# A change to a kernel

A Trainium2 kernel in raw Bass. Each change is traced through the code before it is run; then its result is given, and at the end why.

## The inputs

From the reference program:

~~~python
kernel_name = 'mk_gnn_resnorm_d4_gnn_r8_40c523'
~~~

The reference program's inputs, by name, type and shape:

~~~text
x: float32 [6250, 96]
src: int32 [106250]
dst: int32 [106250]
edge_attr_96: float32 [106250, 96]
edge_weight: float32 [106250]
L0_gnn_Wq: float32 [96, 96]
L0_gnn_bq: float32 [96]
L0_gnn_Wk: float32 [96, 96]
L0_gnn_bk: float32 [96]
L0_gnn_We: float32 [96, 96]
L0_gnn_be: float32 [96]
L0_gnn_Wv: float32 [96, 96]
L0_gnn_bv: float32 [96]
L1_gnn_W_self1: float32 [96, 96]
L1_gnn_W_neigh1: float32 [96, 96]
L1_gnn_W_pool: float32 [96, 96]
L1_gnn_b_pool: float32 [96]
L1_gnn_W_self2: float32 [96, 96]
L1_gnn_W_neigh2: float32 [96, 96]
L1_gnn_g1: float32 [96]
L1_gnn_beta1: float32 [96]
L1_gnn_g2: float32 [96]
L1_gnn_beta2: float32 [96]
L2_gnn_weight: float32 [96, 96]
L2_gnn_bias: float32 [96]
L3_gnn_W: float32 [96, 96]
L3_gnn_bias: float32 [96]
L3_gnn_gamma: float32 [96]
L3_gnn_beta: float32 [96]
~~~

## The kernel

This version passes the check below. Parts that the changes do not touch are left out, as marked.

~~~python
from contextlib import ExitStack
import concourse.bass as bass
from concourse import mybir
P = 128
TQ = 4
QE = TQ * P
GQ = 4
GP = GQ // 2
GT = GQ * TQ
CT = 5
CN = CT * P
CB = 2
# ... lines 13 to 22 left out
I32 = mybir.dt.int32
AX_X = mybir.AxisListType.X
def node_tiles(n):
    body = CT * CB * P
# ... lines 27 to 31 left out
        self.sem, self.base = sem, base
def wait(eng, signal, value):
    if not isinstance(value, int) or value > 0:
        eng.wait_ge(signal.sem, value + signal.base)
def groups(eng, body, n):
    body(0, n == 1)
    if n > 2:
        with eng.Fori(1, n - 1) as i:
            body(i, False)
    if n > 1:
        body(n - 1, True)
def staged(eng, front, back, n, back_first=False):
    def body(i, last):
        for b in range(CB):
            c = i * CB + b
            if not back_first:
                front(c, b, i)
            if not isinstance(c, int) or c > 0:
                back(c - 1, (b - 1) % CB, i if b else i - 1)
            if back_first:
                front(c, b, i)
    groups(eng, body, n)
    back(n * CB - 1, CB - 1, n - 1)
class Steps:
    def __init__(self, eng, signal, base, pin):
        self.eng, self.sem, self.base, self.n, self.pin = eng, signal.sem, base + signal.base, 0, pin
    def did(self, ins):
        ins.then_inc(self.sem, 1)
        self.n += 1
    def settle(self, pinned=False):
        self.eng.wait_ge(self.sem, self.base + self.n)
        if pinned:
            self.eng.sem_inc(self.pin, 1)
def gnn_kernel(nc, N, E, dims, a):
    F = dims["F"]
    NT, ET = node_tiles(N), edge_tiles(E)
    NP, EP = NT * P, ET * P
    NQ, NG = ET // TQ, ET // GT
    NCH, NB = NT // CT, NT // CT // CB
    RP = ET // RJ
    D = F // HEADS
    KV, AGG, PAIR = 2 * F, F + HEADS, 2 * F
    HALF = CN // 2
    assert RP <= P and F % 32 == 0 and F + 1 <= P and NG >= 3 and NB >= 3 and N + P <= NP
    ctx = ExitStack()
    with ctx:
        def sb(name, shape, dt=F32):
            return ctx.enter_context(nc.sbuf_tensor(name, shape, dt))
        def sem(name):
            return ctx.enter_context(nc.semaphore(name))
# ... lines 82 to 89 left out
        rank_rows = dram("rank_rows", (NQ, QE), BF16)
        keep_rows = dram("keep_rows", (NQ, QE), BF16)
        carry_rows = dram("carry_rows", (NQ, QE))
        ident = sb("ident", [P, P])
# ... lines 94 to 99 stand in the diff
        x_nodes = sb("x_nodes", [P, NT, F])
        rank_col = sb("rank_col", [P, ET])
        weight_col = sb("weight_col", [P, ET])
        src_lo = sb("src_lo", [P, ET])
        src_hi = sb("src_hi", [P, ET])
# ... lines 105 to 110 stand in the diff
        w_pool = sb("w_pool", [F + 1, F])
        w_s1 = sb("w_s1", [F, F])
        w_s2 = sb("w_s2", [F, F])
# ... lines 114 to 117 left out
        bn_par = sb("bn_par", [F, 4])
        row_par = sb("row_par", [P, 3, F])
        src_idx = sb("src_idx", [P, GQ, TQ], I32)
# ... lines 121 to 127 stand in the diff
        pick = sb("pick", [P, 2, QE], BF16)
        same = sb("same", [P, 2, TQ, P])
# ... lines 130 to 136 stand in the diff
        got = sb("got", [P, CB, CT, KV])
        table = sb("table", [P, CB, CT, KV])
        q_parts = [got[:, b].bitcast(BF16)[:, :, 0:PARTS * F] for b in range(CB)]
        z_inv = sb("z_inv", [P, CT, HEADS])
        h_a = sb("h_a", [P, CT, F])
        h_b = sb("h_b", [P, CT, F])
# ... lines 143 to 158 left out
        has_in, no_in, r_mean, c_in, c_out, deg_in, tmp_a, tmp_b = (degree[:, n, :] for n in range(8))
        row_of_node = last_edge[:, 3, :]
        bank = [ctx.enter_context(nc.psum_tensor(f"bank{n}", [P, 512], F32)) for n in range(8)]
        W = RJ * P
        flat = wide[0:RP].rearrange("p a n -> p (a n)")
        edge_i = flat[:, 0:W].bitcast(I32)
        prev_i = flat[:, W:2 * W].bitcast(I32)
        carry_f = flat[:, W:2 * W]
# ... lines 167 to 173 stand in the diff
            return b[:, 0:CT * F].rearrange("p (j f) -> p j f", j=CT)
        made = sem("made")
        made_steps = sem("made_steps")
        ready = sem("ready")
        pin = sem("pin")
        held = sem("held")
        held_sp = sem("held_sp")
# ... lines 181 to 186 stand in the diff
        s_nodes = sem("s_nodes")
        prep = Signal(sem("prep"), 0)
        rows_out = sem("rows_out")
# ... lines 190 to 202 left out
        def shared(name, n, totals, slots=0):
            if name not in sems:
                sems[name] = [sem(f"{name}{b}" if slots else name) for b in range(max(slots, 1))]
            found = [Signal(x, sum(totals[:n])) for x in sems[name]]
            return found if slots else found[0]
        class Pass:
            def __init__(self, n):
                def each(name, total):
                    return shared(name, n, [total] * 4, GQ)
                def pairs(name, total):
                    return shared(name, n, [total] * 4, GP)
                self.idx_in = pairs("idx_in", NG * 16)
                self.rows_in = each("rows_in", NG * 16 * TQ)
                self.rank_in = pairs("rank_in", NG * 16)
# ... lines 217 to 224 stand in the diff
                    self.attr_in = shared("attr_in", 0, [0], GP)
                    self.win_in = shared("win_in", 0, [0], GQ)
                    self.pick_done = shared("pick_done", 0, [0])
                    self.q_done = shared("q_done", 0, [0])
                    self.prod_step = shared("prod_step", 0, [0])
                    self.prod_done = shared("prod_done", 0, [0])
                    self.score_step = shared("score_step", 0, [0])
                    self.clip_done = shared("clip_done", 0, [0])
                    self.exp_done = shared("exp_done", 0, [0])
                    self.msg_done = shared("msg_done", 0, [0])
                if n == 1:
                    self.keep_in = shared("keep_in", 0, [0], GP)
                    self.turn_done = shared("turn_done", 0, [0])
                    self.scan_done = shared("scan_done", 0, [0])
                    self.back_done = shared("back_done", 0, [0])
                    self.max_copied = shared("max_copied", 0, [0])
        class Phase:
            def __init__(self, n):
                def two(name, total, steps):
                    return shared(name, n, [NB * total * m for m in steps], CB)
# ... lines 245 to 252 stand in the diff
                self.dve_cols = one("dve_cols",                   (0, 0, 0, 1, 2, 0))
                self.used = one("used",                           (1, 1, 1, 1, 1, 1))
                self.x_done = one("x_done",                       (1, 1, 1, 1, 1, 1))
                self.pe = one("pe",                               (CT, 0, 0, 1, 0, 0))
                self.act = one("act",                             (CT, 0, 0, 1, 0, 1))
                self.turned = one("turned",                       (0, 1, 1, 0, 1, 0))
                self.cols = one("cols",                           (0, 1, 1, 1, 1, 0))
# ... lines 260 to 272 left out
        passes = [Pass(n) for n in range(4)]
        phases = {name: Phase(n) for n, name in enumerate(range(6))}
# ... lines 275 to 284 left out
        def load_window(eng, q, k, j):
            start = eng.value_load(starts[0:1, bass.ds(q * TQ + j, 1)], min_val=0, max_val=NP - P)
            eng.dma_start(q_win[:, k, j, :], q_table[bass.ds(start, P), :]).then_inc(passes[0].win_in[k].sem, 16)
        def load_rank(eng, s, g, h):
            eng.dma_start(rank_row[:, 2 * h:2 * h + 2, :], pair_row(rank_rows, g).to_broadcast([P, 2 * QE])).then_inc(s.rank_in[h].sem, 16)
        def edge_pass_sp(sp, n):
            s = passes[n]
            width = (AGG, PAIR, F, F)[n]
            def load_idx(g, h):
                sp.dma_start(src_idx[:, 2 * h:2 * h + 2, :], a["src_cols"][bass.ds(g * 2, 2)].rearrange("q p t -> p q t")).then_inc(s.idx_in[h].sem, 16)
            def load_carry(g, h):
                sp.dma_start(carry[P - 1:P, 2 * h:2 * h + 2, :], pair_row(carry_rows, g)).then_inc(s.carry_in[h].sem, 16)
            def load_keep(g, h):
                sp.dma_start(keep_row[:, 2 * h:2 * h + 2, :], pair_row(keep_rows, g).to_broadcast([F, 2 * QE])).then_inc(s.keep_in[h].sem, 16)
            def load_attr(g, h):
                sp.dma_start(attr[0:F, 2 * h:2 * h + 2, :], a["attr_cols"][:, bass.ds(g * (2 * QE), 2 * QE)]).then_inc(s.attr_in[h].sem, 16)
            def load_windows(g, h, m, windows):
                for j in range(windows):
                    load_window(sp, g * 2 + m, 2 * h + m, j)
            if n == 0:
                sp.wait_ge(s_first, 16)
                sp.wait_ge(rows_out, 48)
                for b in range(CB):
# ... lines 308 to 313 stand in the diff
                if n == 0:
                    load_attr(h, h)
                    for m in range(2):
# ... lines 317 to 319 left out
            if n == 0:
                sp.dma_start(weight_col[:], a["weight_cols"]).then_inc(s_nodes, 16)
                sp.dma_start(x_nodes[:], a["x_nodes"]).then_inc(s_nodes, 16)
            def body(i, last):
                for h in range(GP):
                    g = i * GP + h
                    if not last:
                        for m in range(2):
                            wait(sp, s.rows_in[2 * h + m], (i + 1) * 16 * TQ)
                        load_idx(g + GP, h)
                        if n == 0:
                            wait(sp, s.q_done, (g + 1) * 2)
                            sp.sem_inc(held_sp, 1)
                            load_attr(g + GP, h)
                            load_windows(g + GP, h, 0, WIN_SP)
                        if n == 0:
                            load_windows(g + GP, h, 1, WIN_SP)
                        else:
                            wait(sp, s.same_done, (g + 1) * 2)
                            sp.sem_inc(held_sp, 1)
                            load_rank(sp, s, g + GP, h)
                        if n == 1:
                            wait(sp, s.scan_done, (g + 1) * 2)
                            sp.sem_inc(held_sp, 1)
                            load_keep(g + GP, h)
                    wait(sp, s.copied, (g + 1) * 2 * TQ)
                    if not last:
                        sp.sem_inc(held_sp, 1)
                        load_carry(g + GP, h)
                    if n == 1:
                        wait(sp, s.max_copied, (g + 1) * 2)
                    sp.dma_start(pair_rows(sums[n], g), out_rows[:, 2 * h:2 * h + 2, :, 0:width].rearrange("p k j w -> p (k j) w")).then_inc(s.out[h].sem, 16)
            groups(sp, body, NG)
        def node_phase_sp(sp, n, out_table, width):
            ph = phases[n]
            def body(i, last):
                for b in range(CB):
                    c = i * CB + b
                    wait(sp, ph.table_done if n in (1, 4) else ph.x_done, c + 1)
                    dst = out_table[:, bass.ds(c * CT, CT), :] if n == 5 else rows_of(out_table, c)
                    sp.dma_start(dst, table[:, b, :, 0:width]).then_inc(ph.chunk_out[b].sem, 16)
            groups(sp, body, NB)
        @block.sync
        def _(sp):
# ... lines 364 to 370 left out
            def load_x(c, b):
                sp.dma_start(h_cols[0:F, b, :], a["x_cols"][:, bass.ds(c * CN, CN)]).then_inc(phases[0].x_in[b].sem, 16)
            for b in range(CB):
                load_x(b, b)
            sp.dma_start(src_lo[:].bitcast(I32).rearrange("p (g t) -> p g t", t=TQ), a["src_cols"].rearrange("g p t -> p g t")).then_inc(s_src, 16)
# ... lines 376 to 381 stand in the diff
                                (w_2, "L2_gnn_weight", "L2_gnn_bias"), (w_s1, "L1_gnn_W_self1", None),
                                (w_s2, "L1_gnn_W_self2", None), (w_n1, "L1_gnn_W_neigh1", None),
                                (w_n2, "L1_gnn_W_neigh2", None), (w_3, "L3_gnn_W", None)):
# ... lines 385 to 392 left out
                for m, v in enumerate(("L3_gnn_bias", "L3_gnn_gamma", "L3_gnn_beta")):
                    sp.dma_start(row_par[:, m, :], a[v].rearrange("(o f) -> o f", o=1).to_broadcast([P, F])).then_inc(s_weights, 16)
# ... lines 395 to 418 left out
            for b in range(CB):
                wait(sp, phases[5].chunk_out[b], 16 * NB)
        def gather(pool, out, src, idx, done):
            pool.indirect_dma_start(out, None, src, bass.IndirectOffsetOnAxis(ap=idx, axis=0)).then_inc(done, 16)
        def edge_pass_pool(pool, n):
# ... lines 424 to 427 left out
            def quad_gather(k):
                for j in range(TQ):
                    gather(pool, rows[:, k, j, 0:width], src, src_idx[:, k, j:j + 1], s.rows_in[k].sem)
            for b in range(CB):
                wait(pool, ph.chunk_out[b], (32 if n == 0 else 16) * NB)
# ... lines 433 to 435 left out
            def body(i, last):
                for k in range(GQ):
# ... lines 438 to 443 stand in the diff
                    quad_gather(k)
            groups(pool, body, NG - 1)
        def node_phase_pool(pool, n, width):
            ph = phases[n]
            at = {1: 0, 2: 1, 4: 2, 5: 3}[n]
            for h in range(GP):
                wait(pool, passes[at].out[h], 16 * NG)
            def body(i, last):
                for b in range(CB):
                    wait(pool, ph.idx_ready, i * CB + b + 1)
                    pool.sem_inc(held, 1)
                    for t in range(CT):
                        gather(pool, got[:, b, t, 0:width], sums[at], node_idx[:, b, t:t + 1], ph.got_in[b].sem)
            groups(pool, body, NB)
        @block.gpsimd
        def _(pool):
            pool.memset(ident[:], 0.0).then_inc(made_steps, 1)
# ... lines 461 to 463 left out
            pool.iota(iota_row[:], [[1, P]], base=0, channel_multiplier=0, allow_small_or_imprecise_dtypes=True).then_inc(made, 1)
# ... lines 465 to 468 left out
            edge_pass_pool(pool, 0)
            node_phase_pool(pool, 1, AGG)
# ... lines 471 to 479 stand in the diff
            pe.wait_ge(made, 4)
            pe.wait_ge(ready, 7)
            ph = phases[0]
            def qkv(i, last):
# ... lines 484 to 492 left out
            for j in range(RJ):
                tr = pe.transpose(bank[5 + j // 4][:, (j % 4) * P:(j % 4) * P + RP], rank_f[:, j * P:(j + 1) * P], ident[0:RP, 0:RP])
            tr.then_inc(ranks_turned, 1)
            def aggregate(s, q, i, k, n, between=None):
                width = AGG if n == 0 else F
                wait(pe, s.same_done, q + 1)
                if n == 0:
                    wait(pe, s.msg_done, q + 1)
                wait(pe, s.carry_in[k // 2], (i + 1) * 16)
                for j in range(TQ):
                    acc = bank[4 + j % 2][:, 0:width]
                    wait(pe, s.copied, q * TQ + j - 1)
                    values = msg[:, k % 2, j, :] if n == 0 else rows[:, k, j, 0:F]
                    pe.matmul(acc, same[:, k % 2, j, :], values, start=True, stop=False)
                    if between:
                        between(j)
                    wait(pe, s.copied, q * TQ + j)
                    pk, pj = (k, j - 1) if j else ((k - 1) % GQ, TQ - 1)
                    pe.matmul(acc, carry[:, k, j * P:(j + 1) * P], out_rows[:, pk, pj, 0:width],
                              start=False, stop=True).then_inc(s.agg_done.sem, 1)
# ... lines 513 to 515 left out
            def keep_clock(n):
                for _ in range(n):
                    pe.matmul(bank[7][:, 0:2 * P], zeros, zeros_row[:], start=False, stop=False, skip_group_check=True)
            def count_nodes(s, q, k):
                wait(pe, s.hot_done, q + 1)
                for j in range(TQ):
                    mm = pe.matmul(hist, hot_lo[:, k % 2, j, :], hot_hi[:, k % 2, j, :], start=False, stop=False, skip_group_check=True)
# ... lines 523 to 525 left out
            def factors(q, i, k, j):
# ... lines 527 to 532 left out
                for m in range(PARTS):
                    mm = pe.matmul(quad(bank[2 + k % 2], F)[:, j, :], pick[:, k % 2, j * P:(j + 1) * P],
# ... lines 535 to 558 left out
            def turn(b0, src, ph_sem=None):
                for t in range(CT):
                    tr = pe.transpose(bank[b0 + t // 4][0:F, (t % 4) * P:(t % 4 + 1) * P], src[:, t, :], ident[:])
# ... lines 562 to 567 left out
            def products1(c, b, i):
# ... lines 569 to 572 left out
                for m, w in enumerate((w_s1, w_s2)):
                    for h in range(2):
                        mm = pe.matmul(bank[3 + 2 * m + h][0:F, 0:HALF], w[:], cols[b][0:F, h * HALF:(h + 1) * HALF], start=True, stop=True)
# ... lines 576 to 579 left out
            def sage(i, last):
                for k in range(GQ):
# ... lines 582 to 584 left out
                    for j in range(TQ):
                        tr = pe.transpose(bank[k % 2][0:F, j * P:(j + 1) * P], rows[:, k, j, F:PAIR], ident[:])
                    tr.then_inc(s1.turn_done.sem, 1)
# ... lines 588 to 591 left out
                    for j in range(TQ):
                        tr = pe.transpose(quad(bank[2 + k % 2], F)[:, j, :], scanned[:, k % 2, j * P:(j + 1) * P], ident[0:F, 0:F])
                    tr.then_inc(s1.back_done.sem, 1)
            groups(pe, sage, NG)
            ph = phases[2]
            def turn2(c, b, i):
# ... lines 598 to 600 left out
                turn(2, h_b).then_inc(ph.turned.sem, 1)
            def products2(c, b, i):
                wait(pe, ph.cols, c + 1)
                wait(pe, ph.x_done, c)
                for m, w in enumerate((w_n1, w_n2)):
                    for h in range(2):
                        mm = pe.matmul(bank[4 + 2 * m + h][0:F, 0:HALF], w[:], cols[2 * b + m][0:F, h * HALF:(h + 1) * HALF], start=True, stop=True)
                mm.then_inc(ph.mult.sem, 1)
            pe.wait_ge(deg_done, 1)
            staged(pe, turn2, products2, NB, back_first=True)
            ph = phases[3]
            def nodes3(i, last):
                for b in range(CB):
                    c = i * CB + b
                    wait(pe, ph.h_done, c + 1)
                    wait(pe, ph.used, c - 1)
                    for t in range(CT):
# ... lines 618 to 636 stand in the diff
                    mm = pe.matmul(five(bank[2 + b])[:, t, :], cols[0][:, t * P:(t + 1) * P], w_2[:], start=True, stop=True)
                mm.then_inc(ph.mult.sem, 1)
            def products4_x(c, b, i):
                wait(pe, ph.x_done, c + 1)
                wait(pe, ph.cols_x, c)
                turn(4, x_new[:, b]).then_inc(ph.turned_x.sem, 1)
                wait(pe, ph.cols_x, c + 1)
                wait(pe, ph.table_done, c)
# ... lines 645 to 652 stand in the diff
            def qkv(i, last):
                for b in range(CB):
                    c = i * CB + b
                    wait(act, ph.used, c - 1)
                    wait(act, ph.chunk_out[b], i * 32)
                    for t in range(CT):
                        wait(act, ph.pe, c * CT + t + 1)
                        act.mul(whole[b][:, t, :], bank[t][:, 0:F], float(D) ** -0.5)
                        act.copy(table[:, b, t, :], bank[t][:, F:3 * F]).then_inc(ph.act.sem, 1)
            groups(act, qkv, NB)
            def copy_tile(s, q, i, k, j, width):
                wait(act, s.agg_done, q * TQ + j + 1)
                if j == 0:
                    wait(act, s.out[k // 2], i * 16)
                act.copy(out_rows[:, k, j, 0:width], bank[4 + j % 2][:, 0:width]).then_inc(s.copied.sem, 1)
            s0 = passes[0]
            act.wait_ge(s_first, 16)
            act.wait_ge(rows_out, 48)
            def attention(i, last):
                for k in range(GQ):
# ... lines 673 to 681 left out
                    for j in range(TQ):
                        if behind and j > 0:
                            copy_tile(s0, q - 1, pi, pk, j, AGG)
                        if j == 1 and k % 2 and not last:
                            wait(act, s0.same_done, q + 1)
# ... lines 687 to 698 left out
            def normalise(ph, out, src, c, second=False):
                m = 1 if second else 0
                wait(act, ph.scale_done_2 if second else ph.scale_done, c)
                for t in range(CT):
                    ins = act.activation(out[:, t, :], src[:, t, :], ACT.Identity, bias=shift[:, m, t:t + 1], scale=rdev[:, m, t:t + 1])
# ... lines 704 to 729 left out
            def plain(n):
                s = passes[n]
                def body(i, last):
                    for k in range(GQ):
                        q = i * GQ + k
                        for j in range(TQ):
                            copy_tile(s, q, i, k, j, F)
                        if n == 1:
                            wait(act, s.back_done, q + 1)
                            act.copy(out_rows[:, k, :, F:PAIR], quad(bank[2 + k % 2], F)).then_inc(s.max_copied.sem, 1)
                groups(act, body, NG)
# ... lines 741 to 744 left out
            def nodes2(i, last):
                for b in range(CB):
                    c = i * CB + b
                    wait(act, ph.turned, c + 1)
                    wait(act, ph.mult, c - 1)
# ... lines 750 to 753 left out
            act.activation(bn_a[:, 0:2], bn_mv[:, :, 1], ACT.Sqrt, bias=eps_z[0:F, 0:1]).then_inc(bn_root, 1)
            ph = phases[3]
            def scale3(c, b):
                wait(act, ph.pe, c - 1)
                act.activation(cols[b][0:F, :], wide[0:F, 0, bass.ds(c * CN, CN)], ACT.Identity, bias=bn_a[:, 6:7], scale=bn_a[:, 2:3]).then_inc(ph.cols.sem, 1)
# ... lines 759 to 761 left out
            def norm3(c, b, i):
                root(ph, c + 1)
                here = x_nodes[:, bass.ds(c * CT, CT), :]
                normalise(ph, here, h_b, c + 1).then_inc(ph.act.sem, 1)
                wait(act, ph.act, c + 1)
                wait(act, ph.chunk_out[b], i * 16)
                for t in range(CT):
                    ins = act.mul(table[:, b, t, 0:F], x_nodes[:, bass.ds(c * CT + t, 1), :].rearrange("p o f -> p (o f)"), c_out[:, bass.ds(c * CT + t, 1)])
                ins.then_inc(ph.x_done.sem, 1)
            act.wait_ge(bn_ready, 2)
# ... lines 772 to 778 stand in the diff
                wait(act, ph.mult, c)
                columns(0, cols[0]).then_inc(ph.cols.sem, 1)
            def out4(c, b, i):
                root(ph, c + 1)
                wait(act, ph.x_done, c + 1)
                act.copy(x_nodes[:, bass.ds(c * CT, CT), :], x_new[:, b]).then_inc(ph.kept.sem, 1)
                wait(act, ph.turned_x, c + 1)
                columns(4, cols[1]).then_inc(ph.cols_x.sem, 1)
                wait(act, ph.mult_x, c + 1)
# ... lines 788 to 794 stand in the diff
                    c = i * CB + b
                    behind = not isinstance(c, int) or c > 0
                    root(ph, c + 1)
# ... lines 798 to 810 left out
        def _(dve):
# ... lines 812 to 815 left out
            dve.memset(zeros_row[:], 0.0).then_inc(ready, 1)
# ... lines 817 to 820 left out
            dve.sem_inc(pin, 1)
# ... lines 822 to 841 left out
            def split(i, last):
                for b in range(CB):
# ... lines 844 to 859 left out
                    dve.sem_inc(ph.used.sem, 1)
                    dve.sem_inc(ph.x_done.sem, 1)
# ... lines 862 to 868 left out
            for lo, hi in ((src_lo, src_hi), (dst_lo, dst_hi)):
                dve.tensor_scalar(hi[:].bitcast(I32), lo[:].bitcast(I32), P.bit_length() - 1, None, ALU.arith_shift_right).then_inc(src_step, 1)
            dve.wait_ge(src_step, 2)
            for lo in (src_lo, dst_lo):
                dve.tensor_scalar(lo[:].bitcast(I32), lo[:].bitcast(I32), P - 1, None, ALU.bitwise_and).then_inc(src_step, 1)
            dve.wait_ge(src_step, 4)
# ... lines 875 to 880 stand in the diff
                    wait(dve, s.agg_done, (q - 1) * TQ)
                at = bass.ds(q * TQ + j, 1)
                mine, theirs = rank_col[:, at], rank_row[:, k, j * P:(j + 1) * P]
                if n == 3:
                    ins = dve.tensor_scalar(same[:, k % 2, j, :], theirs, mine, weight_col[:, at], ALU.is_equal, ALU.mult)
                else:
                    ins = dve.tensor_scalar(same[:, k % 2, j, :], theirs, mine, None, ALU.is_equal)
                if j == TQ - 1:
                    ins.then_inc(s.same_done.sem, 1)
            def same_runs(s, q, i, k, n):
                for j in range(TQ):
                    same_tile(s, q, k, j, n)
            def one_hot(s, q, k, lo, hi):
                wait(dve, s.hist_done, q - 1)
                for j in range(TQ):
                    at = bass.ds(q * TQ + j, 1)
                    dve.tensor_scalar(hot_lo[:, k % 2, j, :], iota_row[:], lo[:, at], None, ALU.is_equal)
                    ins = dve.tensor_scalar(hot_hi[:, k % 2, j, :], iota_row[:, 0:NT], hi[:, at], None, ALU.is_equal)
                ins.then_inc(s.hot_done.sem, 1)
            s0 = passes[0]
            def picks(q, i, k):
                wait(dve, s0.rank_in[k // 2], (i + 1) * 16)
                wait(dve, s0.q_done, q - 1)
                dve.tensor_scalar(pick[:, k % 2, :], rank_row[:, k, :], iota_col[:, 0:1], None, ALU.is_equal).then_inc(s0.pick_done.sem, 1)
            def attention(i, last):
                for k in range(GQ):
# ... lines 907 to 909 left out
                    wait(dve, s0.rows_in[k], (i + 1) * 16 * TQ)
                    wait(dve, s0.q_done, q + 1)
                    dve.tensor_tensor(prod[:], quad(bank[2 + k % 2], F), rows[:, k, :, 0:F], ALU.mult).then_inc(s0.prod_step.sem, 1)
# ... lines 913 to 970 left out
            def per_tile(t, c):
                return t[:, bass.ds(c * CT, CT)].rearrange("p (t o) -> p t o", o=1).to_broadcast([P, CT, F])
            def moments(st, ph, src, second=False):
                m = 1 if second else 0
                for t in range(CT):
                    ins = dve.bn_stats(stats[:, m, t, :], src[:, t, :])
                st.did(ins)
                st.settle(True)
                for t in range(CT):
                    ins = dve.bn_aggr(mean_var[:, m, t, :], stats[:, m, t, :])
# ... lines 981 to 990 left out
            def layer_norm(st, ph, out, src, rounds):
# ... lines 992 to 995 left out
                for t in range(CT):
                    ins = dve.tensor_scalar(out[:, t, :], src[:, t, :], mean_var[:, 0, t, 0:1], rdev[:, 0, t:t + 1], ALU.subtract, ALU.mult)
                return ins
            def indices(ph, c, b):
                dve.tensor_copy(node_idx[:, b, :], row_of_node[:, bass.ds(c * CT, CT)]).then_inc(ph.idx_ready.sem, 1)
            def first_indices(ph):
                for b in range(CB):
                    indices(ph, b, b)
            def next_indices(ph, c, b):
                wait(dve, ph.used, c + 1)
                if not isinstance(c, int) or c < NCH - CB:
                    indices(ph, c + CB, b)
# ... lines 1008 to 1033 left out
            def sage(i, last):
                for k in range(GQ):
# ... lines 1036 to 1042 left out
                    first = isinstance(q, int) and q == 0
# ... lines 1044 to 1063 left out
            def add2(c, b, i):
                wait(dve, ph.mult, c + 1)
                for m in range(2):
                    for h in range(2):
                        part = wide[0:F, m, bass.ds(c * CN + h * HALF, HALF)]
                        ins = dve.tensor_tensor(part, bank[4 + 2 * m + h][0:F, 0:HALF], part, ALU.add)
                ins.then_inc(ph.x_done.sem, 1)
                wait(dve, ph.x_done, c + 1)
                for m in range(2):
                    for h in range(2):
                        valid = min(HALF, N - (c * CN + h * HALF)) if isinstance(c, int) else HALF
                        if valid > 0:
                            ins = dve.bn_stats(bn_stat[:, m, bass.ds(c * 2 + h, 1), :].rearrange("p o s -> p (o s)"),
# ... lines 1077 to 1084 left out
            for m in range(2):
                ins = dve.bn_aggr(bn_mv[:, m, :], bn_stat[:, m, 0:halves, :].rearrange("p c s -> p (c s)"))
# ... lines 1087 to 1100 left out
            dve.sem_inc(bn_ready, 1)
            ph = phases[3]
            def activate(c, b, i):
# ... lines 1104 to 1108 left out
                dve.scalar_tensor_tensor(out=part, in0=part, scalar=0.01, in1=part, op0=ALU.mult, op1=ALU.max).then_inc(ph.h_done.sem, 1)
                assert st.n == 1
            def norm3(c, b, i):
# ... lines 1112 to 1114 left out
                dve.tensor_tensor(h_b[:], five(bank[b]), x_nodes[:, bass.ds(c * CT, CT), :], ALU.add).then_inc(ph.used.sem, 1)
                wait(dve, ph.used, c + 1)
                moments(st, ph, h_b)
                scales(st, ph, c + 1)
                assert st.n == 3
            dve.wait_ge(deg_done, 2)
            staged(dve, activate, norm3, NB)
            def plain(n):
# ... lines 1123 to 1146 stand in the diff
                wait(dve, ph.x_done, c)
                wait(dve, ph.mult, c + 1)
                st.did(dve.tensor_tensor(h_b[:], five(bank[2 + b]), x_nodes[:, bass.ds(c * CT, CT), :], ALU.add))
                st.settle()
                wait(dve, ph.kept, c - 1)
# ... lines 1152 to 1158 stand in the diff
            def over_tiles(m):
                return row_par[:, m:m + 1, :].to_broadcast([P, CT, F])
# ... lines 1161 to 1174 stand in the diff
                st = Steps(dve, ph.dve_2, c * 6, pin)
                y = x_new[:, b]
                wait(dve, ph.act, c + 1)
                st.did(dve.tensor_tensor(y, y, over_tiles(1), ALU.mult))
# ... lines 1179 to 1186 left out
            def nodes5(i, last):
                for b in range(CB):
                    c = i * CB + b
                    behind = not isinstance(c, int) or c > 0
                    first = sum5(c, b, i)
                    if behind:
                        second = residual5(c - 1, 1 - b)
                    scales(first, ph, c + 1)
                    assert first.n == 5
# ... lines 1196 to 1202 stand in the diff
            'L1_gnn_W_self1', 'L1_gnn_W_neigh1', 'L1_gnn_W_pool', 'L1_gnn_b_pool', 'L1_gnn_W_self2',
            'L1_gnn_W_neigh2', 'L1_gnn_g1', 'L1_gnn_beta1', 'L1_gnn_g2', 'L1_gnn_beta2', 'L2_gnn_weight',
            'L2_gnn_bias', 'L3_gnn_W', 'L3_gnn_bias', 'L3_gnn_gamma', 'L3_gnn_beta']
def laid_out(inputs):
    import numpy as np
    x = np.asarray(inputs["x"])
    src, dst = np.asarray(inputs["src"]), np.asarray(inputs["dst"])
# ... lines 1210 to 1212 left out
    nt, et = node_tiles(n), edge_tiles(e)
# ... lines 1214 to 1218 left out
    dp = padded(dst, et * P, n)
    before = np.full((et * P,), -1, dst.dtype)
    before[1:] = dp[:-1]
    tiles = dp.reshape(et, P)
    return n, e, f, {
        "x_nodes": np.ascontiguousarray(xp.reshape(nt, P, f).transpose(1, 0, 2)),
        "x_cols": np.ascontiguousarray(xp.T),
# ... lines 1226 to 1231 stand in the diff
        "attr_cols": np.ascontiguousarray(padded(attr, et * P, 0).T),
        **{name: np.ascontiguousarray(inputs[name]) for name in _WEIGHTS},
    }
def kernel(**inputs):
# ... lines 1236 to 1244 left out
    got = _run(nc, [{"in_" + name: v for name, v in arrays.items()}], core_ids=[0]).results[0]["out"]
    return got.transpose(1, 0, 2).reshape(nt * P, f)[:n]
~~~

## The check

Each version is built for the chip and then run in the instruction-level simulator with its race detector on. The run must end, and the outputs must be finite and agree with the reference within bounds. A version can fail by a data race, a semaphore race, a deadlock, NaN or inf, wrong values, a read of memory that it has not written, or a refusal by the build. The simulator fills memory that was never written with NaN and refuses most reads of bytes that still belong to an earlier tile. The race detector takes semaphore waits and drains, with what follows from them, as order. Queue order serves between TensorE's matmuls and transposes, except in the row-tile case below; on another engine it does not order a compute instruction's write after an earlier compute instruction's read, whatever the distance. It also counts as data races, when nothing orders them, two engines on one PSUM bank and 32-partition quadrant, reads included; two matmuls from different row tiles of one tiling mode into one bank and quadrant; and two Pool instructions in which different Q7 cores both read or both write the same 16 partitions, the cores being counted from each operand's start partition. A wait on an engine's compute instruction covers its earlier compute instructions. Most reads of SBUF or PSUM bytes last written under another tensor's name are refused, padding included.

## Change 1, to the kernel above

~~~diff
--- before.py
+++ after.py
@@ -94,6 +94,7 @@
         iota_row = sb("iota_row", [P, P], BF16)
         zeros_row = sb("zeros_row", [P, 2 * P], BF16)
         zeros = zeros_row[:, 0:P]
+        wide_zeros = zeros_row[:].rearrange("p (o e) -> p o e", o=1).to_broadcast([P, 2, 2 * P])
         upto = sb("upto", [P, P])
         ones = sb("ones", [P, P])
         iota_col = sb("iota_col", [P, 1])
@@ -105,6 +106,10 @@
         dst_lo = sb("dst_lo", [P, ET])
         dst_hi = sb("dst_hi", [P, ET])
         starts = sb("starts", [1, ET], I32)
+        offs = sb("offs", [1, ET], I32)
+        cont = sb("cont", [F, NQ])
+        quad_i = sb("quad_i", [F, 2, NQ], I32)
+        part_sum = sb("part_sum", [F, 2])
         wide = sb("wide", [P, 2, NP])
         w_qkv = sb("w_qkv", [F + 1, 3 * F])
         w_e = sb("w_e", [F + 1, F])
@@ -121,7 +126,6 @@
         rows = sb("rows", [P, GQ, TQ, KV])
         attr = sb("attr", [F + 1, GQ, QE])
         rank_row = sb("rank_row", [P, GQ, QE], BF16)
-        keep_row = sb("keep_row", [F, GQ, QE], BF16)
         carry = sb("carry", [P, GQ, QE])
         q_win = sb("q_win", [P, GQ, TQ, PARTS * F], BF16)
         out_rows = sb("out_rows", [P, GQ, TQ, KV])
@@ -130,7 +134,6 @@
         prod = sb("prod", [P, TQ, F])
         score = sb("score", [P, TQ, HEADS])
         msg = sb("msg", [P, 2, TQ, AGG])
-        scanned = sb("scanned", [F, 2, QE])
         hot_lo = sb("hot_lo", [P, 2, TQ, P], BF16)
         hot_hi = sb("hot_hi", [P, 2, TQ, NT], BF16)
         node_idx = sb("node_idx", [P, CB, CT], I32)
@@ -167,7 +170,11 @@
         rank_f, new_f, hold_f, keep_f = (flat[:, m * W:(m + 1) * W] for m in range(2, 6))
         rank_b = same[0:RP, 0].rearrange("p j e -> p (j e)").bitcast(BF16)
         keep_b = same[0:RP, 1].rearrange("p j e -> p (j e)").bitcast(BF16)
+        pass0_only = q_win[0:F].rearrange("f k j w -> f (k j w)")
+        keep_row = pass0_only[:, 0:GQ * QE].rearrange("f (k e) -> f k e", k=GQ)
+        scanned = pass0_only[:, GQ * QE:GQ * QE + 4 * QE].bitcast(F32).rearrange("f (k e) -> f k e", k=2)
         whole = [h_a, h_b]
+        acc = wide[0:F].rearrange("f a n -> f (a n)")
         def quad(b, w):
             return b[:, 0:TQ * w].rearrange("p (j f) -> p j f", j=TQ)
         def five(b):
@@ -181,6 +188,8 @@
         held_act = sem("held_act")
         s_edges = sem("s_edges")
         s_first = sem("s_first")
+        s_quads = sem("s_quads")
+        offs_done = sem("offs_done")
         s_src = sem("s_src")
         s_weights = sem("s_weights")
         s_qkv = sem("s_qkv")
@@ -217,8 +226,9 @@
                 self.carry_in = pairs("carry_in", NG * 16)
                 self.out = pairs("out", NG * 16)
                 self.same_done = shared("same_done", n, [NQ] * 4)
-                self.agg_done = shared("agg_done", n, [ET] * 4)
-                self.copied = shared("copied", n, [ET] * 4)
+                self.agg_done = shared("agg_done", n, [ET, ET, NQ, NQ])
+                self.copied = shared("copied", n, [ET, ET, NQ, NQ])
+                self.held = shared("held_col", n, [0, 0, NQ, NQ])
                 self.hot_done = shared("hot_done", n, [NQ] * 4)
                 self.hist_done = shared("hist_done", n, [NQ] * 4)
                 if n == 0:
@@ -245,8 +255,9 @@
                 def one(name, steps):
                     return shared(name, n, [NCH * m for m in steps])
                 self.x_in = two("x_in", 16,                       (1, 0, 0, 0, 0, 0))
-                self.idx_ready = one("idx_ready",                 (0, 1, 1, 0, 1, 1))
-                self.got_in = two("got_in", 16 * CT,              (0, 1, 1, 0, 1, 1))
+                self.idx_ready = one("idx_ready",                 (0, 1, 1, 0, 0, 0))
+                self.got_in = two("got_in", 16 * CT,              (0, 1, 1, 0, 0, 0))
+                self.fetched = one("fetched",                     (0, 0, 0, 0, 1, 1))
                 self.chunk_out = two("chunk_out", 16,             (2, 1, 0, 1, 1, 1))
                 self.dve = one("dve",                             (5, 7, 0, 3, 4, 5))
                 self.dve_2 = one("dve_2",                         (0, 0, 0, 0, 0, 6))
@@ -308,6 +319,15 @@
                     wait(sp, phases[0].chunk_out[b], 32 * NB)
             for h in range(GP):
                 load_idx(h, h)
+            if n >= 2:
+                def indices(i, last):
+                    for h in range(GP):
+                        if not last:
+                            for m in range(2):
+                                wait(sp, s.rows_in[2 * h + m], (i + 1) * 16 * TQ)
+                            load_idx((i + 1) * GP + h, h)
+                groups(sp, indices, NG)
+                return
             for h in range(GP):
                 load_rank(sp, s, h, h)
                 load_carry(h, h)
@@ -376,6 +396,8 @@
             sp.dma_start(dst_lo[:].bitcast(I32), a["dst_cols"]).then_inc(s_src, 16)
             ph = phases[0]
             sp.dma_start(starts[:], a["tile_first"]).then_inc(s_first, 16)
+            sp.dma_start(quad_i[:, 0, :], a["quad_first"].to_broadcast([F, NQ])).then_inc(s_quads, 16)
+            sp.dma_start(quad_i[:, 1, :], a["quad_before"].to_broadcast([F, NQ])).then_inc(s_quads, 16)
             def load_weights():
                 n = 0
                 for t, w, b in ((w_e, "L0_gnn_We", "L0_gnn_be"), (w_pool, "L1_gnn_W_pool", "L1_gnn_b_pool"),
@@ -438,6 +460,8 @@
                     wait(pool, s.idx_in[k // 2], (i + 2) * 16)
                     if n == 0:
                         wait(pool, s.msg_done, i * GQ + k + 1)
+                    elif n >= 2:
+                        wait(pool, s.agg_done, i * GQ + k + 1)
                     else:
                         wait(pool, s.agg_done, (i * GQ + k + 1) * TQ)
                     pool.sem_inc(held, 1)
@@ -471,9 +495,7 @@
             edge_pass_pool(pool, 1)
             node_phase_pool(pool, 2, PAIR)
             edge_pass_pool(pool, 2)
-            node_phase_pool(pool, 4, F)
             edge_pass_pool(pool, 3)
-            node_phase_pool(pool, 5, F)
         @block.tensor
         def _(pe):
             pe.wait_ge(s_qkv, 16 * 6)
@@ -618,19 +640,40 @@
                         tr = pe.transpose(five(bank[b])[:, t, :], cols[b][0:F, t * P:(t + 1) * P], ident[0:F, 0:F])
                     tr.then_inc(ph.pe.sem, 1)
             groups(pe, nodes3, NB)
-            def plain(n):
+            def fetch(c, b0):
+                for t in range(CT):
+                    tr = pe.transpose(five(bank[b0])[:, t, :], acc[:, bass.ds((c * CT + t) * P, P)], ident[0:F, 0:F])
+                return tr
+            def windows(n):
                 s = passes[n]
+                for m in range(2):
+                    pe.matmul(bank[4 + m][0:F, :], zeros_row[:, 0:F], wide_zeros, start=True, stop=True)
                 def body(i, last):
                     for k in range(GQ):
+                        q = i * GQ + k
+                        _, at = nc.values_load_multi_w_load_instructions(offs[0:1, bass.ds(q * TQ, TQ)], engines=[pe.engine],
+                                                                         min_val=0, max_val=QE - P)
+                        wait(pe, s.same_done, q + 1)
                         wait(pe, s.rows_in[k], (i + 1) * 16 * TQ)
-                        aggregate(s, i * GQ + k, i, k, n, lambda j: keep_clock(2))
+                        wait(pe, s.copied, q - 1)
+                        for j in range(TQ):
+                            here = bass.ds(at[j], P) if j else slice(0, P)
+                            mm = pe.matmul(bank[4 + k % 2][0:F, here], rows[:, k, j, 0:F], same[:, k % 2, j, :],
+                                           start=(j == 0), stop=(j == TQ - 1), skip_group_check=True)
+                        mm.then_inc(s.agg_done.sem, 1)
                 groups(pe, body, NG)
-            plain(2)
+            pe.wait_ge(offs_done, 2)
+            windows(2)
             ph = phases[4]
+            def fetch4(c):
+                wait(pe, ph.used, c)
+                fetch(c, 7).then_inc(ph.fetched.sem, 1)
             def products4(c, b, i):
                 wait(pe, ph.h_done, c + 1)
                 wait(pe, ph.cols, c)
                 turn(0, h_a).then_inc(ph.turned.sem, 1)
+                if not isinstance(c, int) or c < NCH - 1:
+                    fetch4(c + 1)
                 wait(pe, ph.cols, c + 1)
                 wait(pe, ph.x_done, c - 1)
                 for t in range(CT):
@@ -645,8 +688,18 @@
                 for t in range(CT):
                     mm = pe.matmul(five(bank[6])[:, t, :], cols[1][0:F, t * P:(t + 1) * P], w_3[:], start=True, stop=True)
                 mm.then_inc(ph.mult_x.sem, 1)
+            wait(pe, passes[2].copied, NQ)
+            fetch4(0)
             staged(pe, products4, products4_x, NB)
-            plain(3)
+            windows(3)
+            ph = phases[5]
+            def fetch5(i, last):
+                for b in range(CB):
+                    c = i * CB + b
+                    wait(pe, ph.used, c - 1)
+                    fetch(c, b).then_inc(ph.fetched.sem, 1)
+            wait(pe, passes[3].copied, NQ)
+            groups(pe, fetch5, NB)
         @block.scalar
         def _(act):
             ph = phases[0]
@@ -772,7 +825,23 @@
             act.wait_ge(deg_done, 2)
             scale3(0, 0)
             staged(act, next_scale3, norm3, NB)
-            plain(2)
+            def windows(n):
+                s = passes[n]
+                def body(i, last):
+                    for k in range(GQ):
+                        q = i * GQ + k
+                        first = act.value_load(starts[0:1, bass.ds(q * TQ, 1)], min_val=0, max_val=N)
+                        wait(act, s.copied, q)
+                        act.mul(part_sum[:, k % 2:k % 2 + 1], acc[:, bass.ds(first, 1)], cont[:, bass.ds(q, 1)]).then_inc(s.held.sem, 1)
+                        wait(act, s.agg_done, q + 1)
+                        act.copy(acc[:, bass.ds(first + 1, QE - 1)], bank[4 + k % 2][0:F, 1:QE])
+                        wait(act, s.held, q + 1)
+                        act.activation(acc[:, bass.ds(first, 1)], bank[4 + k % 2][0:F, 0:1], ACT.Identity,
+                                       bias=part_sum[:, k % 2:k % 2 + 1]).then_inc(s.copied.sem, 1)
+                groups(act, body, NG)
+            wait(act, phases[3].pe, NCH)
+            act.wait_ge(offs_done, 2)
+            windows(2)
             ph = phases[4]
             def columns4(c, b, i):
                 wait(act, ph.turned, c + 1)
@@ -788,7 +857,7 @@
                 wait(act, ph.chunk_out[b], i * 16)
                 act.copy(table[:, b, :, 0:F], five(bank[6])).then_inc(ph.table_done.sem, 1)
             staged(act, columns4, out4, NB)
-            plain(3)
+            windows(3)
             ph = phases[5]
             def nodes5(i, last):
                 for b in range(CB):
@@ -875,6 +944,12 @@
             for part in (src_lo, src_hi, dst_lo, dst_hi):
                 dve.tensor_copy(part[:], part[:].bitcast(I32)).then_inc(src_step, 1)
             dve.wait_ge(src_step, 8)
+            dve.wait_ge(s_first, 16)
+            dve.wait_ge(s_quads, 32)
+            by_quad = starts[:].rearrange("o (q t) -> o q t", t=TQ)
+            dve.tensor_tensor(offs[:].rearrange("o (q t) -> o q t", t=TQ), by_quad, by_quad[:, :, 0:1].to_broadcast([1, NQ, TQ]),
+                              ALU.subtract).then_inc(offs_done, 1)
+            dve.tensor_tensor(cont[:], quad_i[:, 0, :], quad_i[:, 1, :], ALU.is_equal).then_inc(offs_done, 1)
             dve.wait_ge(ranked, 1)
             def same_tile(s, q, k, j, n):
                 if j == 0:
@@ -1123,24 +1198,32 @@
                 s = passes[n]
                 def body(i, last):
                     for k in range(GQ):
-                        wait(dve, s.rank_in[k // 2], (i + 1) * 16)
-                        same_runs(s, i * GQ + k, i, k, n)
+                        q = i * GQ + k
+                        wait(dve, s.agg_done, q - 1)
+                        if n == 3:
+                            for j in range(TQ):
+                                at = bass.ds(q * TQ + j, 1)
+                                ins = dve.tensor_scalar(same[:, k % 2, j, :], iota_row[:], rank_col[:, at], weight_col[:, at], ALU.is_equal, ALU.mult)
+                        else:
+                            ins = dve.tensor_tensor(same[:, k % 2], iota_row[:].rearrange("p (o e) -> p o e", o=1).to_broadcast([P, TQ, P]),
+                                                    rank_col[:, bass.ds(q * TQ, TQ)].rearrange("p (t o) -> p t o", o=1).to_broadcast([P, TQ, P]),
+                                                    ALU.is_equal)
+                        ins.then_inc(s.same_done.sem, 1)
                 groups(dve, body, NG)
             plain(2)
             ph = phases[4]
             def sums4(c, b, i):
                 st = Steps(dve, ph.dve_cols, c * 2, pin)
-                wait(dve, ph.got_in[b], (i + 1) * 16 * CT)
+                wait(dve, ph.fetched, c + 1)
                 wait(dve, ph.turned, c)
                 wait(dve, ph.x_done, c - 1)
                 here = x_nodes[:, bass.ds(c * CT, CT), :]
-                st.did(dve.tensor_tensor(h_b[:], got[:, b, :, 0:F], per_tile(c_in, c), ALU.mult))
+                st.did(dve.tensor_tensor(h_b[:], five(bank[7]), per_tile(c_in, c), ALU.mult))
                 st.did(dve.tensor_tensor(h_a[:], here, per_tile(no_in, c), ALU.mult))
                 st.settle()
+                dve.sem_inc(ph.used.sem, 1)
                 dve.tensor_tensor(h_a[:], h_a[:], h_b[:], ALU.add).then_inc(ph.h_done.sem, 1)
                 wait(dve, ph.h_done, c + 1)
-                dve.sem_inc(ph.used.sem, 1)
-                next_indices(ph, c, b)
                 assert st.n == 2
             def norm4(c, b, i):
                 st = Steps(dve, ph.dve, c * 4, pin)
@@ -1152,7 +1235,6 @@
                 wait(dve, ph.turned_x, c - 1)
                 layer_norm(st, ph, x_new[:, b], h_b, c + 1).then_inc(ph.x_done.sem, 1)
                 assert st.n == 4
-            first_indices(ph)
             staged(dve, sums4, norm4, NB)
             plain(3)
             ph = phases[5]
@@ -1161,14 +1243,13 @@
             def sum5(c, b, i):
                 st = Steps(dve, ph.dve, c * 5, pin)
                 y = whole[b][:]
-                wait(dve, ph.got_in[b], (i + 1) * 16 * CT)
+                wait(dve, ph.fetched, c + 1)
                 wait(dve, ph.act, c - 1)
-                st.did(dve.tensor_tensor(y, got[:, b, :, 0:F], per_tile(has_in, c), ALU.mult))
+                st.did(dve.tensor_tensor(y, five(bank[b]), per_tile(has_in, c), ALU.mult))
                 st.settle()
+                dve.sem_inc(ph.used.sem, 1)
                 st.did(dve.tensor_tensor(y, y, over_tiles(0), ALU.add))
                 st.settle()
-                dve.sem_inc(ph.used.sem, 1)
-                next_indices(ph, c, b)
                 moments(st, ph, y)
                 return st
             def residual5(c, b):
@@ -1196,7 +1277,6 @@
                     if behind:
                         scales(second, ph, c, True)
                         assert second.n == 6
-            first_indices(ph)
             groups(dve, nodes5, NB)
             scales(residual5(NCH - 1, CB - 1), ph, NCH, True)
 _WEIGHTS = ['L0_gnn_Wq', 'L0_gnn_bq', 'L0_gnn_Wk', 'L0_gnn_bk', 'L0_gnn_We', 'L0_gnn_be', 'L0_gnn_Wv', 'L0_gnn_bv',
@@ -1226,6 +1306,8 @@
         "dst_tiles": tiles,
         "dst_before": before.reshape(et, P),
         "tile_first": np.ascontiguousarray(tiles[:, 0]).reshape(1, et),
+        "quad_first": np.ascontiguousarray(tiles[::TQ, 0]).reshape(1, et // TQ),
+        "quad_before": np.ascontiguousarray(before.reshape(et, P)[::TQ, 0]).reshape(1, et // TQ),
         "dst_cols": np.ascontiguousarray(tiles.T),
         "src_cols": np.ascontiguousarray(padded(src, et * P, n).reshape(et // TQ, TQ, P).transpose(0, 2, 1)),
         "weight_cols": np.ascontiguousarray(padded(weight, et * P, 0).reshape(et, P).T),
~~~

### Trace

1. The hunks in order.
- `wide_zeros`: a [P,2,256] broadcast view of `zeros_row`.
- New `offs`, `cont`, `quad_i`, `part_sum`; the tensors `keep_row` and `scanned` go, and return as views of `q_win[0:F]`. `acc` is a flat view of `wide[0:F]`.
- Semaphores `s_quads`, `offs_done`, `held_col`. `agg_done` and `copied` count quads in passes 2 and 3. `idx_ready` and `got_in` drop phases 4 and 5; `fetched` is added.
- SP: passes 2 and 3 load only indices; two DMAs fill `quad_i`.
- Pool: waits `agg_done` per quad; the node gathers of phases 4 and 5 go.
- PE: `windows` into banks 4 and 5, `fetch4` into bank 7, `fetch5` into banks 0 and 1.
- ACT: `windows` copies PSUM into `acc`. DVE: `offs`, `cont`, a new `same`, PSUM sources in `sums4` and `sum5`.
- Host: `quad_first`, `quad_before`.

2. Views of `q_win`. `keep_row` takes bf16 elements 0 to 2047 of a partition; `scanned` takes 2048 to 4095, which is 1024 fp32 or [2,512]. `q_win` has 16*PARTS*F. The asserts admit F = 32, 64 or 96, and PARTS is left out; F = 96 with PARTS = 3 gives 4608, while F = 64 with PARTS = 3 would be short. The size stays a residual risk. Order: the first `load_keep` of pass 1 follows SP's `wait(sp, s.copied, ...)` of pass 0 and phase 1's `table_done`. The last pass 0 copy needs `msg_done`, hence the products that consumed `q_done`, so PE's reads of `q_win` are over. The allocated tensor is the same one, so no foreign name is involved.

3. `offs` and `cont`. DVE waits `s_first` 16 and `s_quads` 32 (two DMAs of 16). The subtraction is exact for small integers. `offs_done` reaches 2, and PE and ACT both wait for 2 before reading. `quad_before[0]` is -1, so `cont[0]` is 0. All operands start at partition 0. This closes.

4. Semaphore bases. Pass 3 starts `agg_done` at 2*ET+NQ, and pass 2 gives NQ increments, one per quad on the last matmul. `copied` matches, as does `held_col`. `rank_in`, `carry_in` and `out` still reserve totals for pass 2 that nobody increments; does pass 3 wait on them? DVE's `rank_in` wait is removed, ACT calls `windows`, PE no longer calls `aggregate`, and Pool's `out` waits went with `node_phase_pool(4/5)`. No printed line waits there.

5. SP indices. The first trip loads h = 0, 1. Body(0, False) waits `rows_in` 64 for the two slots, then loads group 1; body(NG-1, True) does nothing. That is NG loads per pair, matching `idx_in` NG*16. Pool's (i+2)*16 is met. At pass 3, can the first `load_idx` overwrite indices still being read? SP has passed phase 4's `table_done`, which needs pass 2's sums and so all its gathers. Closed.

6. PE `windows`. The zero matmuls fill all 512 columns of banks 4 and 5. Earlier users: `products2` output was read by DVE before `bn_ready`; in phase 4 `turn(4, ...)` was read by ACT before `cols_x` c+1, which PE waited for. For q = 0 and 1 the `copied` wait is skipped, as each bank is fresh; for q = 2 it is `copied` 1, so quad 0 has left bank 4. At middle q, `same[:, k%2]` is rewritten only after `agg_done` q-1, which covers quad q-2. `rows[:, k]` is refilled after `agg_done` q+1.

7. Accumulation bits. j = 0 has start=True at columns 0:128, which clears bits over the whole bank; j = 1 to 3 add where the bit is set and overwrite elsewhere. This is what the Trainium skill's PSUM page gives: `first_mm` clears the bits over the bank in the written quadrants, not the data. Overlapping tile windows therefore sum properly. Columns that no tile names keep an older quad's finite values or the zeros. Do these reach the result? The tail beyond the last edge is overwritten from the next quad's `first`. A node with no edge may keep a stale value, but phase 5 multiplies by `has_in`. Phase 4 uses `c_in` and adds `no_in`; the definition of `c_in` is left out. Column offsets end at 384+128 = 512, inside the bank.

8. ACT `windows`. Quad q reads `acc[first]` after `copied` q, so the previous write has landed. `part_sum` slot k%2 was last read by quad q-2, covered too. The copy writes first+1 to first+511 and does not touch `first`; the activation on `first` waits `held` q+1, which orders the mul's read and the `part_sum` write. `copied` on the activation covers the earlier copy. At q = 0 the stale `acc[first]` is finite, multiplied by 0. A node spanning two quads gets its held sum through `cont` = 1; one spanning a whole quad has its total in column 0 and is carried again.

9. Start of `acc`. ACT waits `phases[3].pe` NCH, so its own `scale3` reads of `wide`, and DVE's work before `h_done`, have ended. In pass 3, does ACT overwrite `acc` before PE's last `fetch4`? That fetch is issued in `products4(NCH-2)`, before the last `turned`, which ACT waits for; the wait covers earlier PE instructions. Closed. The fetch covers NT*P = NP columns, all holding finite `wide` values beforehand.

10. Phase 4. `fetch4(0)` waits `copied` NQ. `products4(c)` waits `h_done` c+1, then `fetch4(c+1)` waits `used` c+1, which DVE raises after `st.settle()`, so the bank 7 read is complete. DVE's `sums4(c+1)` waits `fetched` c+2, met there without waiting for later DVE work. Banks 0, 1, 2, 3, 4, 5 and 6 serve the others, so bank 7 is private. The last trip, c = NCH-1, is an int and fetches nothing. No cycle.

11. Phase 5. `fetch5` waits `used` c-1, skipped for c = 0 and 1; c = 2 waits 1, after DVE read bank 0. `sum5` raises `used` after its settle. Banks 0 and 1 were last read by ACT's `columns(0, ...)`, ordered by `cols`. The `did` count of `sum5` remains 5.

12. Operand legality. `same` compares bf16 `iota_row` with fp32 `rank_col`, both in SBUF from partition 0. `picks` compares the same rank with a row index of the window at `starts`, so rank is dst minus the tile's first; matching `iota_row` is the right form. The 3-D `wide_zeros` against a 2-D 512-column output has equal counts and 512 columns; whether the builder compares ranks cannot be read here. The register-held PSUM start is a multiple of one fp32.

13. Forecast: no fault found. The riskiest new access is ACT's write into `acc` across the hand-over from phase 4 to pass 3, closed by `wait(act, ph.turned, c + 1)`; next is the partial rewrite of banks 4 and 5, closed by `wait(pe, s.copied, q - 1)` and the initial zero matmuls. What remains is the unseen size of `q_win`, the masking in `c_in` and a builder check on the new operands.

Verdict before the run: it passes the check (chance of passing: 75 in 100).

### Result

The version was refused by the build.

~~~text
AssertionError: a register-held lhsT / LDWEIGHTS address is not supported with float32 operands
  line 48, in body: front(c, b, i)
  line 676, in products4: fetch4(c + 1)
  line 670, in fetch4: fetch(c, 7).then_inc(ph.fetched.sem, 1)
  line 645, in fetch: tr = pe.transpose(five(bank[b0])[:, t, :], acc[:, bass.ds((c * CT + t) * P, P)], ident[0:F, 0:F])
~~~

## Trying a fix

The message says that a float32 lhsT may not have a register-held address. In `fetch`, `pe.transpose` takes `acc[:, bass.ds((c * CT + t) * P, P)]` as its input, which is the stationary operand. `fetch4(0)` has a plain number, but inside `staged` the call `front(c, b, i)` reaches `fetch4(c + 1)` with `c` from a `Fori` register, so the address lies in a register. The change's `fetch` brought this in; `fetch5` has the same slip. Swapping the operands would not turn the columns, so here each chunk is first copied to a fixed place, as `nodes3` has it in `cols`. ACT wrote `acc` and can copy it. `carry` is free after pass 1: two chunks take 1280 of its 2048 columns. This repair takes one count for chunks copied, and a wait on `fetched` before a slot is refilled.

~~~diff
--- before.py
+++ after.py
@@ -176,4 +176,6 @@
         whole = [h_a, h_b]
         acc = wide[0:F].rearrange("f a n -> f (a n)")
+        carry_flat = carry[0:F].rearrange("f k e -> f (k e)")
+        acc_cols = [carry_flat[:, b * CN:(b + 1) * CN] for b in range(CB)]
         def quad(b, w):
             return b[:, 0:TQ * w].rearrange("p (j f) -> p j f", j=TQ)
@@ -259,4 +261,5 @@
                 self.got_in = two("got_in", 16 * CT,              (0, 1, 1, 0, 0, 0))
                 self.fetched = one("fetched",                     (0, 0, 0, 0, 1, 1))
+                self.brought = one("brought",                     (0, 0, 0, 0, 1, 1))
                 self.chunk_out = two("chunk_out", 16,             (2, 1, 0, 1, 1, 1))
                 self.dve = one("dve",                             (5, 7, 0, 3, 4, 5))
@@ -641,7 +644,8 @@
                     tr.then_inc(ph.pe.sem, 1)
             groups(pe, nodes3, NB)
-            def fetch(c, b0):
+            def fetch(ph, c, b, b0):
+                wait(pe, ph.brought, c + 1)
                 for t in range(CT):
-                    tr = pe.transpose(five(bank[b0])[:, t, :], acc[:, bass.ds((c * CT + t) * P, P)], ident[0:F, 0:F])
+                    tr = pe.transpose(five(bank[b0])[:, t, :], acc_cols[b][:, t * P:(t + 1) * P], ident[0:F, 0:F])
                 return tr
             def windows(n):
@@ -666,7 +670,7 @@
             windows(2)
             ph = phases[4]
-            def fetch4(c):
+            def fetch4(c, b):
                 wait(pe, ph.used, c)
-                fetch(c, 7).then_inc(ph.fetched.sem, 1)
+                fetch(ph, c, b, 7).then_inc(ph.fetched.sem, 1)
             def products4(c, b, i):
                 wait(pe, ph.h_done, c + 1)
@@ -674,5 +678,5 @@
                 turn(0, h_a).then_inc(ph.turned.sem, 1)
                 if not isinstance(c, int) or c < NCH - 1:
-                    fetch4(c + 1)
+                    fetch4(c + 1, 1 - b)
                 wait(pe, ph.cols, c + 1)
                 wait(pe, ph.x_done, c - 1)
@@ -690,5 +694,5 @@
                 mm.then_inc(ph.mult_x.sem, 1)
             wait(pe, passes[2].copied, NQ)
-            fetch4(0)
+            fetch4(0, 0)
             staged(pe, products4, products4_x, NB)
             windows(3)
@@ -698,5 +702,5 @@
                     c = i * CB + b
                     wait(pe, ph.used, c - 1)
-                    fetch(c, b).then_inc(ph.fetched.sem, 1)
+                    fetch(ph, c, b, b).then_inc(ph.fetched.sem, 1)
             wait(pe, passes[3].copied, NQ)
             groups(pe, fetch5, NB)
@@ -843,9 +847,21 @@
             act.wait_ge(offs_done, 2)
             windows(2)
+            def bring(ph, c, b):
+                act.copy(acc_cols[b], acc[:, bass.ds(c * CN, CN)]).then_inc(ph.brought.sem, 1)
+            def first_bring(ph, s):
+                wait(act, s.copied, NQ)
+                for b in range(CB):
+                    bring(ph, b, b)
+            def next_bring(ph, c, b):
+                if not isinstance(c, int) or c < NCH - CB:
+                    wait(act, ph.fetched, c + 1)
+                    bring(ph, c + CB, b)
             ph = phases[4]
+            first_bring(ph, passes[2])
             def columns4(c, b, i):
                 wait(act, ph.turned, c + 1)
                 wait(act, ph.mult, c)
                 columns(0, cols[0]).then_inc(ph.cols.sem, 1)
+                next_bring(ph, c, b)
             def out4(c, b, i):
                 root(ph, c + 1)
@@ -860,8 +876,10 @@
             windows(3)
             ph = phases[5]
+            first_bring(ph, passes[3])
             def nodes5(i, last):
                 for b in range(CB):
                     c = i * CB + b
                     behind = not isinstance(c, int) or c > 0
+                    next_bring(ph, c, b)
                     root(ph, c + 1)
                     if behind:
~~~

Every transpose in `fetch` now reads a fixed address, and only ACT's copy holds a register. ACT copies chunk `c + 2` after `fetched` `c + 1`, which PE reaches without that copy, so no cycle arises. The last copy precedes `turned` `NCH`, on which ACT waits before pass 3 rewrites `acc`. No SBUF is added, only one semaphore. The ACT and DVE blocks of the change had not been built yet, so a refusal or race there may still show. Chance of passing: 72 in 100.

The patched version passed the check.

The run confirms that the chunk copies in `carry` build and pass; the patched version was not run on a chip. The patch cures the fault. It gives up only the direct read of `acc`. "only ACT's copy holds a register" is true of the fetch path alone: `at[j]` and `first` in `windows` are register-held too. In phase 4 the wait on `fetched` adds no order beyond `turned`, which `columns4` has already awaited.

## Why change 1 failed

The rule that decides comes from the message: this build takes no register-held start for a float32 stationary operand. The Trainium skill's page "TensorE: Matmul & The Clock Gate" makes that operand the input of a transpose, since `out = in.T @ identity`, and `wide`, under `acc`, has the default `dt=F32`. Before the change the printed transposes inside hardware loops took this operand at Python offsets, and the node rows of phases 4 and 5 came by Pool's gathers, without TensorE.

On a chip. The build refuses this version, so no program exists and nothing reaches a chip.

The trace in hindsight. Step 12 left out the deciding check. It looked at `same`, `wide_zeros` and the register-held PSUM start, but not the input slice of `acc` in `fetch`. Steps 9 to 11 discussed the fetch for ordering, banks and coverage, so the legality of its operand was assumed. The "no fault found" of step 13 rests on that gap, although the step did leave "a builder check on the new operands" open.

The printed code showed the contrast. In `nodes3` the transposed operand is `cols[b][0:F, t * P:(t + 1) * P]`, in `turn` it is `src[:, t, :]`, and in `windows` the stationary operand is `rows[:, k, j, 0:F]`. Their indices are Python integers inside the hardware loop. Of the printed lines, only `fetch` indexes that operand by `c`, and `groups` makes `c` a register in its middle trips.

Step 10 came close: it treated the last trip's `c` as an integer, but did not ask what the middle trips hold. The doubts in steps 2 and 12 about the `q_win` size and `wide_zeros` do not come true: both lines stand unchanged in the patched version, which passes.

To carry over. When a change makes a TensorE transpose or matmul read a float32 stationary operand at a computed offset, check whether that offset is register-held, whether from a value load or from a loop variable in the middle trips of `groups`, because this build refuses a register-held lhsT address with float32.
